# A change to a kernel

A Trainium2 kernel in raw Bass. Each change is traced through the code before it is run; then its result is given, and at the end why.

## The inputs

From the reference program:

~~~python
kernel_name = 'mk_decoder_postln_d1_seqx_r4_97d4a1'
~~~

The reference program's inputs, by name, type and shape:

~~~text
x: float32 [32, 128, 1024]
ctx_4096: float32 [32, 128, 1024]
L0_attn_wq: float32 [1024, 1024]
L0_attn_wk: float32 [256, 1024]
L0_attn_wv: float32 [256, 1024]
L0_attn_wo: float32 [1024, 1024]
L0_xattn_weight: float32 [128, 128, 3]
L0_ffn_A: float32 [8, 16, 1024]
L0_ffn_B: float32 [8, 1024, 16]
L0_ffn_Wr: float32 [8, 1024]
L0_ffn_br: float32 [8]
~~~

## The kernel

This version passes the check below. Parts that the changes do not touch are left out, as marked.

~~~python
from contextlib import ExitStack
import numpy as np
import concourse.bass as bass
from concourse import mybir
F32 = mybir.dt.float32
F32R = mybir.dt.float32r
ALU = mybir.AluOpType
ACT = mybir.ActivationFunctionType
AX = mybir.AxisListType
B, S, D = 32, 128, 1024
P = 128
KT = D // P
HEADS, KVH, DH = 32, 8, 32
# ... lines 14 to 17 left out
HALF = DH // 2
BANK = 512
KV = KVH * DH
NG = 3
SLOTS = NG * KT
R, H = 16, 8
HR = H * R
LOWW = HR + H
FFN_SCALE = float(H) * 2.0
# ... lines 27 to 29 left out
TAPS = 3
SIM_PAD = 16
SIM_TABLE = (0, 0, 1, 2, 2)
RUNS = [(-(-S * m // TAPS), S * (m + 1) // TAPS) for m in range(TAPS)]
EDGES = [RUNS[m][1] for m in range(TAPS - 1)]
assert [SIM_TABLE[2 * e + k] for e in range(2) for k in range(TAPS)] == \
    [(TAPS * c + k) // S for c in EDGES for k in range(TAPS)]
def after(t, per, k):
    return t * per + k
def arrivals(t, par):
    return (t - par) * (16 // 2) + 16
def wait(eng, sem, count):
    if isinstance(count, int) and count <= 0:
        return
    eng.wait_ge(sem, count)
def valid(t):
    return not isinstance(t, int) or 0 <= t < B
def at_step(t, n):
    return isinstance(t, int) and t == n
def steps(eng, step, first, last, lead, tail):
    lo, hi = first + lead, last - tail + 1
    assert lo % 2 == 0 and hi % 2 == 0
    for t in range(first, lo):
        step(t, t % 2)
    with eng.Fori(lo // 2, hi // 2) as i:
        step(i * 2, 0)
        step(i * 2 + 1, 1)
    for t in range(hi, last + 1):
        step(t, t % 2)
def later_weights(weights):
    hi, lo = (weights[:, part * NG * KT * BANK:(part + 1) * NG * KT * BANK] for part in range(2))
    both = weights[:].rearrange("p (l m) -> p l m", l=2)
    rest = KT * D + D
    return (both[:, :, 0:KT * D].rearrange("p l (t n) -> p l t n", t=KT),
            hi[:, rest:rest + KT * 2 * LOWW].rearrange("p (t l n) -> p t l n", t=KT, l=2),
            both[:, :, KT * D:rest],
            lo[:, rest:rest + 2 * TAPS * P].rearrange("p (l n) -> p l n", l=2))
def build(nc, xT, x, ctx_in, wqkv, wo, wx, wa, wb, br, rope, mask, ident, out):
    ot_dram = nc.dram_tensor("ot_scratch", [B, P, D], F32, kind="Internal").ap()
    cs_dram = nc.dram_tensor("cs_scratch", [B, 4, BANK], F32, kind="Internal").ap()
    sim_dram = nc.dram_tensor("sim_scratch", [B, len(SIM_TABLE), D + SIM_PAD], F32, kind="Internal").ap()
    with ExitStack() as both:
        weights = both.enter_context(nc.sbuf_tensor("weights", [P, 2 * NG * KT * BANK], F32R))
        raw = both.enter_context(nc.sbuf_tensor("raw", [P, 2, D], F32))
        halves = both.enter_context(nc.sbuf_tensor("halves", [P, 2, 2, KT, S], F32R))
        wo_ps = [both.enter_context(nc.psum_tensor(f"wo_ps{n}", [P, BANK], F32)) for n in range(2)]
        xn0 = both.enter_context(nc.sbuf_tensor("xn0", [P, D], F32))
        handoff = (
            xn0, [both.enter_context(nc.semaphore(f"xn_in{n}")) for n in range(2)],
            [both.enter_context(nc.semaphore(f"o_in{n}")) for n in range(2)],
            both.enter_context(nc.semaphore("o_hi")),
            both.enter_context(nc.semaphore("o_lo")),
            both.enter_context(nc.semaphore("wo_done")),
            [both.enter_context(nc.semaphore(f"ot_out{n}")) for n in range(NU)],
            both.enter_context(nc.semaphore("ot_read")),
            both.enter_context(nc.semaphore("sim_made")),
            both.enter_context(nc.semaphore("sim_out")),
            (raw[:, 0, 0:D // 4], raw[:, 0, D // 4:BANK], raw[:, 0, BANK:D]))
        with ExitStack() as ctx:
            part1(nc, ctx, weights, raw, halves, wo_ps, handoff, xT, ctx_in, wqkv, wo, wx, wa, wb,
                  rope, mask, ident, x, ot_dram, cs_dram, sim_dram)
        with ExitStack() as ctx:
            part2(nc, ctx, weights, raw, halves, wo_ps, handoff, x, br, ident, ot_dram, sim_dram, out)
def part1(nc, ctx, weights, raw, halves, wo_ps, handoff, xT, ctx_in, wqkv, wo, wx, wa, wb,
          rope, mask, ident, x, ot_dram, cs_dram, sim_dram):
    def sb(name, shape, dt=F32):
        return ctx.enter_context(nc.sbuf_tensor(name, shape, dt))
    def ps(name):
        return ctx.enter_context(nc.psum_tensor(name, [P, BANK], F32))
    def sem(name):
        return ctx.enter_context(nc.semaphore(name))
# ... lines 101 to 105 left out
    mask_t = sb("mask_t", [P, S])
    id_t = sb("id_t", [P, P])
    ones = sb("ones", [P, 32])
    rot1 = sb("rot1", [P, 2, BANK])
    rot2 = sb("rot2", [P, 2, BANK])
# ... lines 111 to 114 left out
    kt = sb("kt", [P, NU, 2, BANK], F32R)
    sm = sb("sm", [P, 2, BANK])
    smin = sb("smin", [P, 2, NI])
    pexp = sb("pexp", [P, 2, BANK])
    psum_row = sb("psum_row", [P, 2, NI])
    prec = sb("prec", [P, 2, NI])
    pn = sb("pn", [P, 2, BANK])
    pt = sb("pt", [P, NU, NI, NJ, S])
    ot = sb("ot", [P, NU, BANK])
# ... lines 124 to 126 left out
    csum = sb("csum", [P, BANK])
    qkv_ps = wo_ps + [ps("qkv_ps2")]
# ... lines 129 to 171 left out
    LAST = B + 1
    LEAD, TAIL = 4, 4
    PERIOD = SLOTS // NC
    ADDS = 1 + 2 * NU
# ... lines 176 to 183 left out
    HD = D // 2
# ... lines 185 to 190 left out
    wo_sb, wa_sb, wb_sb, wx_sb = later_weights(weights)
    LATER = KT + 3
    BY_POOL = (1, 4, 8, 9)
    HA = KT // 2 * LOWW
# ... lines 195 to 197 left out
    def later_parts(n):
# ... lines 199 to 201 left out
        if n == KT + 1:
            return [(src, wb_sb[:, 0], wb_sb[:, 1])]
        k = slice((n - KT) // 2 * KT // 2, ((n - KT) // 2 + 1) * KT // 2)
        half = (src[:, 0:HA].rearrange("p (t n) -> p t n", n=LOWW), wa_sb[:, k, 0], wa_sb[:, k, 1])
        return [half, (src[:, HA:HA + TAPS * P], wx_sb[:, 0], wx_sb[:, 1])] if n == KT else [half]
    def later_done(eng, n):
        by = n in BY_POOL
        wait(eng, later_lo[by], sum((m in BY_POOL) == by for m in range(n + 1)))
# ... lines 210 to 213 left out
    def _(sp):
# ... lines 215 to 221 left out
        def load_later(n):
# ... lines 223 to 231 left out
            dst, arrived = landing[lands(n)], later_in[lands(n)]
            if n < KT:
                sp.dma_start(dst, wo[:, n, :]).then_inc(arrived, 16)
            elif n == KT + 1:
                sp.dma_start(dst, wb).then_inc(arrived, 16)
            else:
                sp.dma_start(dst[:, 0:HA], wa[:, (n - KT) // 2 * HA:((n - KT) // 2 + 1) * HA]).then_inc(arrived, 16)
            if n == KT:
                sp.dma_start(dst[:, HA:HA + TAPS * P], wx).then_inc(arrived, 16)
# ... lines 241 to 247 left out
        def load_sums():
# ... lines 249 to 251 left out
            for dst, at, width in ((sqs, 0, QD + 1), (nbs, D, QD)):
                sp.dma_start(dst, bass.AP(tensor=sums.tensor, offset=sums.offset + at,
# ... lines 254 to 263 left out
        for n in range(PIECES):
            wait(sp, w_lo, n - STAGES + 1)
            sp.dma_start(stage(n), wqkv[n // GP, :, (n % GP) * WK:(n % GP + 1) * WK, :]).then_inc(w_in[n % STAGES], 16)
            if n == PIECES - 1:
                sp.dma_start(rope_t[:], rope).then_inc(consts_in, 16)
                sp.dma_start(mask_t[:], mask).then_inc(consts_in, 16)
                sp.dma_start(id_t[:], ident).then_inc(consts_in, 16)
# ... lines 271 to 273 left out
        def step(t, par):
# ... lines 275 to 287 left out
            if at_step(t, LAST):
                store_own()
            if valid(b) and not at_step(b, B - 1):
                wait(sp, ot_read, after(b, NU, 2))
                sp.dma_start(ot_dram[b, :, BANK:D], ot[:, 1]).then_inc(ot_out[1], 16)
# ... lines 293 to 307 left out
            if valid(a):
                wait(sp, ot_read, after(a, NU, 1))
                sp.dma_start(ot_dram[a, :, 0:BANK], ot[:, 0]).then_inc(ot_out[0], 16)
            if at_step(t, B - 1):
                load_later(4)
        steps(sp, step, 0, LAST, LEAD, TAIL)
# ... lines 314 to 316 left out
    def _(pe):
        def project(t, par, g, k):
# ... lines 319 to 324 left out
            for n, (xl, wl) in enumerate(((0, 0), (0, 1), (1, 0))):
                mm = pe.matmul(qkv_ps[g][:], xs[:, par, xl, k], w_sb[:, wl, g, k],
                               start=(k == 0 and n == 0), stop=(k == KT - 1 and n == 2))
            if k == KT - 1:
                mm.then_inc(qkv_done, 1)
        def turn_k(t, u):
# ... lines 331 to 337 left out
            for i in range(NI):
                mm = pe.transpose(turn_ps[:, i * P:(i + 1) * P], kx[:, u, i], id_t[:])
            mm.then_inc(kx_turned, 1)
        def turn_q(t, u, half):
            wait(pe, roped, after(t, ADDS, 2 + 2 * u + half))
            if half == 1:
# ... lines 344 to 350 left out
            for n in range(NJ):
                tile = half * NJ + n
                mm = pe.transpose(turn_ps[:, n * P:(n + 1) * P], qn[u][:, tile * P:(tile + 1) * P], id_t[:])
            mm.then_inc(q_turned, 1)
        def score(a, c):
# ... lines 356 to 359 left out
            for pair in range(2):
                tile, keys = 2 * j + pair, slice(pair * 2 * P, (pair + 1) * 2 * P)
                for part in range(2):
                    mm = pe.matmul(s_ps[:, keys], qt[:, u, tile * P:(tile + 1) * P], kt[:, u, part, keys],
                                   start=(part == 0), stop=(part == 1))
            mm.then_inc(scored, 1)
        def turn_p(a, c):
            wait(pe, scaled, after(a, NC, c + 1))
            wait(pe, pt_read, after(a, NC, c - 1))
            for i in range(NI):
                mm = pe.transpose(pt_ps[c % 2][:, i * P:(i + 1) * P], pn[:, c % 2, i * P:(i + 1) * P], id_t[:])
            mm.then_inc(p_turned, 1)
        def weigh(a, par, u):
            wait(pe, pt_read, after(a, NC, NJ * (u + 1)))
            wait(pe, ot_read, after(a, NU, u))
            for i in range(NI):
                g = NI * u + i
                mm = pe.matmul(o_ps[32 * i:32 * i + 32, :], v_t[:, par, g * DH:(g + 1) * DH],
                               pt[:, u, i].rearrange("p j s -> p (j s)"), start=True, stop=True,
                               tile_position=(0, 32 * i))
            mm.then_inc(pv_done, 1)
        def sum_ctx(t):
# ... lines 382 to 387 left out
            for m in range(4):
                src = (sq, nb)[m // 2]
                mm = pe.matmul(turn_ps[32 * m:32 * m + 32, :], ones[:], src[:, (m % 2) * BANK:(m % 2 + 1) * BANK],
                               start=True, stop=True, tile_position=(0, 32 * m))
            mm.then_inc(summed, 1)
        def project_out(n, k):
# ... lines 394 to 399 left out
            for m, (ol, wl) in enumerate(((0, 0), (0, 1), (1, 0))):
                mm = pe.matmul(wo_ps[n][:], halves[:, 0, ol, k], wo_sb[:, wl, k, n * BANK:(n + 1) * BANK],
                               start=(k == 0 and m == 0), stop=(k == KT - 1 and m == 2))
            if k == KT - 1:
                mm.then_inc(wo_done, 1)
        def step(t, par):
# ... lines 406 to 450 left out
        steps(pe, step, 0, LAST, LEAD, TAIL)
    @block.vector
    def _(dve):
        dve.memset(ones[:], 1.0).then_inc(set_up, 1)
        for n in range(PIECES):
            dve.wait_ge(w_hi, n + 1)
            dve.tensor_tensor(w_piece(n, 1), stage(n), w_piece(n, 0).bitcast(F32), ALU.subtract).then_inc(w_lo, 1)
        def rotate(t, par, g):
            r = (par + g) % 2
            src, width = qkv_ps[g], KV if g == 0 else BANK
# ... lines 461 to 463 left out
            added = after(t, ADDS, 1) if g == 2 else after(t - 1, ADDS, 3 + 2 * g)
            wait(dve, roped, added)
# ... lines 466 to 469 left out
            dve.tensor_tensor(o1, q3, cos, ALU.mult)
            for z in range(2):
                sin = tab[:, 1, 0, z * HALF:(z + 1) * HALF].unsqueeze(1).broadcast_to([P, heads, HALF])
                ins = dve.tensor_tensor(o2[:, :, z * HALF:(z + 1) * HALF],
                                        q3[:, :, (1 - z) * HALF:(2 - z) * HALF], sin, ALU.mult)
            if g == 0:
                wait(dve, pv_done, after(t - 2, NU, NU))
                ins = dve.tensor_copy(v_t[:, par], src[:, KV:2 * KV])
            ins.then_inc(rope_read, 1)
        def low_q(t, u, half):
            wait(dve, qt_hi, after(t, TURNS, 2 * u + half + 1))
            lo = qt[ROWS:P, u, half * BANK:(half + 1) * BANK]
            dve.tensor_tensor(lo, turn_ps[ROWS:P, :], lo.bitcast(F32), ALU.subtract).then_inc(qt_lo, 1)
        def low_k(t, u):
            wait(dve, kt_hi, after(t, NU, u + 1))
            dve.tensor_tensor(kt[:, u, 1], turn_ps[:], kt[:, u, 0].bitcast(F32), ALU.subtract).then_inc(kt_lo, 1)
        def mask_min(a, c):
# ... lines 487 to 489 left out
            for i in range(NI):
                ins = dve.tensor_tensor_reduce(sm[:, c % 2, i * P:(i + 1) * P], s_ps[:, i * P:(i + 1) * P],
                                               mask_t[:], 1.0, 3e38, ALU.add, ALU.min, smin[:, c % 2, i:i + 1])
            ins.then_inc(masked, 1)
# ... lines 494 to 502 left out
        def low_later(n):
            dve.wait_ge(later_hi, n + 1)
            for src, hi, lo in later_parts(n):
                ins = dve.tensor_tensor(lo, src, hi.bitcast(F32), ALU.subtract)
            ins.then_inc(later_lo[0], 1)
# ... lines 508 to 512 left out
        def cosine(m):
# ... lines 514 to 517 left out
            dve.tensor_tensor(value, norm[:, 0:QD], norm[:, m:QD + m], ALU.mult).then_inc(cos_step, 1)
            dve.wait_ge(cos_step, 3 + m)
            dve.tensor_tensor(value, value, total, ALU.mult).then_inc(sim_made, 1)
        dve.wait_ge(consts_in, 48)
        def step(t, par):
            a, b = t - 1, t - 2
            if at_step(t, 0):
# ... lines 525 to 527 left out
                dve.tensor_tensor(xs[:, 1, 1], xraw[:, 1], xs[:, 1, 0].bitcast(F32), ALU.subtract).then_inc(x_lo, 2)
# ... lines 529 to 569 left out
            if at_step(t, LAST):
# ... lines 571 to 574 left out
        steps(dve, step, 0, LAST, LEAD, TAIL)
    @block.scalar
    def _(act):
        def high_x(t, par):
            wait(act, x_in[par], arrivals(t, par))
            wait(act, qkv_done, after(t - 2, NG, NG))
            nc.scalar.copy(xs[:, par, 0], xraw[:, par]).then_inc(x_hi, 1)
# ... lines 582 to 585 left out
        def high_q(t, u, half):
            wait(act, q_turned, after(t, TURNS, 2 * u + half + 1))
            wait(act, scored, after(t - 1, NC, NJ * (u + 1)))
            nc.scalar.copy(qt[:, u, half * BANK:(half + 1) * BANK], turn_ps[:]).then_inc(qt_hi, 1)
        def high_k(t, u):
            wait(act, kx_turned, after(t, NU, u + 1))
            wait(act, scored, after(t - 1, NC, NJ * (u + 1)))
            nc.scalar.copy(kt[:, u, 0], turn_ps[:]).then_inc(kt_hi, 1)
        def exponent(a, c):
# ... lines 595 to 597 left out
            for i in range(NI):
                ins = nc.scalar.activation(pexp[:, c % 2, i * P:(i + 1) * P], sm[:, c % 2, i * P:(i + 1) * P],
                                           ACT.Exp, bias=smin[:, c % 2, i:i + 1], scale=-1.0,
                                           accum_out=psum_row[:, c % 2, i:i + 1])
            ins.then_inc(expd, 1)
        def read_ot(a, u):
# ... lines 604 to 608 left out
            nc.scalar.copy(ot_last if at_step(a, B - 1) and u == 1 else ot[:, u], o_ps[:]).then_inc(ot_read, 1)
        def read_sums(t):
            wait(act, summed, after(t, 1, 1))
            wait(act, cs_out, after(t, 16, 0))
            nc.scalar.copy(csum[:], turn_ps[:]).then_inc(cs_read, 1)
        def high_later(n):
# ... lines 615 to 618 left out
            for src, hi, _ in parts:
                ins = nc.scalar.copy(hi, src)
            ins.then_inc(later_hi, 1)
        high_x(0, 0)
        for n in range(PIECES):
            act.wait_ge(w_in[n % STAGES], 16 * (n // STAGES + 1))
            nc.scalar.copy(w_piece(n, 0), stage(n)).then_inc(w_hi, 1)
# ... lines 626 to 631 left out
        def high_out(t):
            act.wait_ge(o_in[t], 16)
            act.wait_ge(qkv_done, after(B - 2 + t, NG, NG))
            nc.scalar.copy(halves[:, t, 0].rearrange("p t s -> p (t s)"), raw[:, t]).then_inc(o_hi, 1)
        def step(t, par):
# ... lines 637 to 687 left out
        steps(act, step, 0, LAST, LEAD, TAIL)
    @block.gpsimd
    def _(pool):
        def low_x(t, par, half):
            k = slice(half * KT // 2, (half + 1) * KT // 2)
            wait(pool, x_hi, after(t, 1, 1))
            pool.tensor_tensor(xs[:, par, 1, k], xraw[:, par, k], xs[:, par, 0, k].bitcast(F32),
                               ALU.subtract).then_inc(x_lo, 1)
        def neighbour(t, half):
            lo, hi = half * HD, min((half + 1) * HD, D - 1)
            wait(pool, c_in, after(t, 16, 16))
            wait(pool, summed, after(t - 1, 1, 1))
            pool.tensor_tensor(nb[:, lo:hi], ctx_t[:, lo:hi], ctx_t[:, lo + 1:hi + 1], ALU.mult).then_inc(nb_done, 1)
        def add_k(t, par):
# ... lines 702 to 704 left out
            for u in range(NU):
                cols = slice(u * P, (u + 1) * P)
                one, two = (rot[:, r, cols].rearrange("p (a i d) -> p a i d", a=2, d=DH) for rot in (rot1, rot2))
                for copy in range(2):
                    ins = pool.tensor_tensor(diagonal(kx[:, u].rearrange("p i c -> p (i c)"), copy), one, two, ALU.add)
            ins.then_inc(roped, 1)
        def add_q(t, par, u, half):
            r = (par + 1 + u) % 2
            cols = slice(half * BANK // 2, (half + 1) * BANK // 2)
            wait(pool, rope_read, after(t, NG, 2 + u))
            wait(pool, q_turned, after(t - 1, TURNS, 2 * u + half + 1))
            one, two = (rot[:, r, cols].rearrange("p (n c) -> p n c", c=ROWS).unsqueeze(2)
                        .broadcast_to([P, NJ, 2, ROWS]) for rot in (rot1, rot2))
            pool.tensor_tensor(qn[u][:, half * BANK:(half + 1) * BANK].rearrange("p (n x c) -> p n x c", x=2, c=ROWS),
                               one, two, ALU.add).then_inc(roped, 1)
        def scale(a, c):
            wait(pool, inverted, after(a, NC, c + 1))
            wait(pool, p_turned, after(a, NC, c - 1))
            pool.tensor_tensor(pn[:, c % 2].rearrange("p (i s) -> p i s", i=NI),
                               pexp[:, c % 2].rearrange("p (i s) -> p i s", i=NI),
                               prec[:, c % 2].unsqueeze(2).broadcast_to([P, NI, S]), ALU.mult).then_inc(scaled, 1)
# ... lines 726 to 730 left out
        def low_later(n):
            pool.wait_ge(later_hi, n + 1)
            for src, hi, lo in later_parts(n):
                ins = pool.tensor_tensor(lo, src, hi.bitcast(F32), ALU.subtract)
            ins.then_inc(later_lo[1], 1)
        def low_out(t, half):
            cols = slice(half * HD, (half + 1) * HD)
            pool.wait_ge(o_hi, t + 1)
            hi, lo = (halves[:, t, part].rearrange("p t s -> p (t s)")[:, cols] for part in range(2))
            pool.tensor_tensor(lo, raw[:, t, cols], hi.bitcast(F32), ALU.subtract).then_inc(o_lo, 1)
        def step(t, par):
# ... lines 742 to 773 left out
            if at_step(t, LAST):
# ... lines 775 to 777 left out
        steps(pool, step, 0, LAST, LEAD, TAIL)
# ... lines 779 to 782 left out
def diagonal(blocks, copy):
    return bass.AP(tensor=blocks.tensor, offset=blocks.offset + copy * 2 * DH,
                   ap=[list(blocks.ap[0]), [2 * P, 2], [P + DH, 2], [1, DH]])
def part2(nc, ctx, weights, raw, halves, wo_ps, handoff, x, br, ident, ot_dram, sim_dram, out):
    def sb(name, shape, dt=F32):
        return ctx.enter_context(nc.sbuf_tensor(name, shape, dt))
    def ps(name):
        return ctx.enter_context(nc.psum_tensor(name, [P, BANK], F32))
    def sem(name):
        return ctx.enter_context(nc.semaphore(name))
    wo_sb, wa_sb, wb_sb, wx_sb = later_weights(weights)
    wx_sb = wx_sb.rearrange("p l (k o) -> p l k o", k=TAPS)
    PB = 3
# ... lines 796 to 803 left out
    prod = sb("prod", [P, PB, BANK])
    prods = sb("prods", [P, PB, 2, BANK], F32R)
    late = sb("late", [P, 2, 2, D])
    xt = sb("xt", [P, 2, KT, S], F32R)
    br_t = sb("br_t", [P, H])
    id_t = sb("id2_t", [P, P])
    lowhi = sb("lowhi", [P, LOWW])
    low = sb("low", [P, LOWW])
# ... lines 812 to 815 left out
    grec = sb("grec", [P, 1])
    gated = sb("gated", [P, HR])
    lt = sb("lt", [P, 2, S], F32R)
    power = sb("power", [P, 1])
    stats = [sb(f"stats{n}", [P, 2, 6]) for n in range(3)]
    mv = [sb(f"mv{n}", [P, 2]) for n in range(3)]
    var = [sb(f"var{n}", [P, 1]) for n in range(3)]
    rstd = [sb(f"rstd{n}", [P, 1]) for n in range(3)]
    nmean3 = sb("nmean3", [P, 1])
    shift3 = sb("shift3", [P, 1])
    x2, res = late[:, 0], late[:, 1]
    conv_ps = [ps("conv_ps0"), ps("conv_ps1")]
    ffn_ps = [ps("ffn_ps0"), ps("ffn_ps1")]
    consts_in = sem("consts2_in")
    set_up = sem("set_up2")
    att_in = [sem("att_in0"), sem("att_in1")]
    added = [sem(f"added{n}") for n in range(3)]
    counted = [sem(f"counted{n}") for n in range(3)]
    averaged = [sem(f"averaged{n}") for n in range(3)]
    var_done = [sem(f"var_done{n}") for n in range(3)]
    rstd_done = [sem(f"rstd_done{n}") for n in range(3)]
    normed = [sem(f"normed{n}") for n in range(3)]
    prod_done = sem("prod_done")
    prod_hi = sem("prod_hi")
    prod_lo = sem("prod_lo")
    conv_done = sem("conv_done")
    x2_turned = sem("x2_turned")
    xt_hi = sem("xt_hi")
    xt_lo = sem("xt_lo")
    low_done = sem("low_done")
    low_step = sem("low_step")
    gate_in = sem("gate_in")
    gate_done = sem("gate_done")
    gated_done = sem("gated_done")
    low_turned = sem("low_turned")
    lt_hi = sem("lt_hi")
    lt_lo = sem("lt_lo")
    ffn_done = sem("ffn_done")
    held = sem("held2")
    shifted = sem("shifted")
    stored = [sem("stored0"), sem("stored1")]
    LAST = B + 2
    LEAD, TAIL = 6, 5
    UNITS = 2 * TAPS
    SLOTS2 = 2 * KT
# ... lines 861 to 866 stand in the diff
    @block.sync
    def _(sp):
        def load_o(t, par):
            wait(sp, o_lo, after(t - 2, 2, 2))
            sp.dma_start(oraw[:, par], ot_dram[t]).then_inc(o_in[par], 16)
        def load_xn(t, par):
            wait(sp, added[0], after(t - 2, 2, 2))
            sp.dma_start(xn[par][:], x[t]).then_inc(xn_in[par], 16)
        def load_att(t, h):
            cols = slice(h * BANK, (h + 1) * BANK)
            wait(sp, prod_done, after(t - 1, UNITS, TAPS * (h + 1)))
            for (first, last), row in zip(RUNS, (0, 2, 3)):
                sp.dma_start(att[first:last, :, cols],
                             sim_dram[t, row, cols].unsqueeze(0).unsqueeze(0).broadcast_to([last - first, TAPS, BANK])
                             ).then_inc(att_in[h], 16)
            rows = sim_dram[t, 0:TAPS, cols]
            both_edges = bass.AP(tensor=rows.tensor, offset=rows.offset, ap=[[2 * (D + SIM_PAD), 2]] + [list(d) for d in rows.ap])
            sp.dma_start(att[EDGES[0]:EDGES[1] + 1:EDGES[1] - EDGES[0], :, cols], both_edges).then_inc(att_in[h], 16)
        sp.wait_ge(sim_made, 2)
        for n, shift in ((0, 1), (1, 1), (3, 0), (4, 0)):
            sp.dma_start(sim_row(sim_dram, n, shift), right).then_inc(sim_out, 16)
        sp.dma_start(id_t[:], ident).then_inc(consts_in, 16)
        sp.dma_start(br_t[:], br).then_inc(consts_in, 16)
        def step(t, par):
            if at_step(t, 0):
                sp.wait_ge(ot_read, NU * B)
                sp.dma_start(ot_dram[B - 1, :, BANK:D], ot_last).then_inc(ot_out[1], 16)
                sp.wait_ge(sim_out, 16 * 7)
                load_att(0, 0)
                load_att(0, 1)
                for u in range(NU):
                    sp.wait_ge(ot_out[u], 16 * B)
            if valid(t + 2):
                load_o(t + 2, par)
            if valid(t + 1):
                load_xn(t + 1, 1 - par)
            if valid(t) and not at_step(t, 0):
                load_att(t, 0)
            if valid(t - 3):
                wait(sp, normed[2], after(t - 3, 1, 1))
                sp.dma_start(out[t - 3], res[:, 1 - par]).then_inc(stored[1 - par], 16)
            if valid(t) and not at_step(t, 0):
                load_att(t, 1)
        steps(sp, step, 0, LAST, LEAD, TAIL)
        for par in range(2):
            sp.wait_ge(stored[par], 16 * B // 2)
    @block.tensor
    def _(pe):
        def project(t, par, n, k):
            if n == 0 and k == 0:
                wait(pe, o_lo, after(t, 2, 2))
            if k == 0:
                wait(pe, added[0], after(t - 1, 2, n + 1))
            for m, (ol, wl) in enumerate(((0, 0), (0, 1), (1, 0))):
                mm = pe.matmul(wo_ps[n][:], os_t[:, par, ol, k], wo_sb[:, wl, k, n * BANK:(n + 1) * BANK],
                               start=(k == 0 and m == 0), stop=(k == KT - 1 and m == 2))
            if k == KT - 1:
                mm.then_inc(wo_done, 1)
        def convolve(t, m):
            h, k = divmod(m, TAPS)
            wait(pe, prod_lo, after(t, UNITS, m + 1))
            if k == 0:
                wait(pe, added[1], after(t - 1, 2, h + 1))
            for n, (wl, xl) in enumerate(((0, 0), (1, 0), (0, 1))):
                mm = pe.matmul(conv_ps[h][:], wx_sb[:, wl, k], prods[:, m % PB, xl],
                               start=(k == 0 and n == 0), stop=(k == TAPS - 1 and n == 2))
            mm.then_inc(conv_done, 1)
        def turn_x2(t, par, n):
# ... lines 935 to 961 stand in the diff
            o, c, f, z = t, t - 1, t - 2, t - 3
            for s in range(SLOTS2):
                if valid(f) and s + SLOTS2 in conv_at(f):
                    convolve(f, conv_at(f).index(s + SLOTS2))
                if valid(c) and s in conv_at(c):
                    convolve(c, conv_at(c).index(s))
                if valid(z) and s == 2:
                    expand(z)
                if valid(f):
                    if s in (9, 10):
                        turn_x2(f, par, s - 9)
                    if s == 13:
                        reduce_rank(f)
                    if s == 15:
# ... lines 976 to 982 stand in the diff
        dve.memset(x1[:, :, 0:1], 0.0).then_inc(set_up, 1)
        dve.memset(x1[:, :, D + 1:D + 2], 0.0).then_inc(set_up, 1)
        def add(t, par, n, half):
            cols = slice(half * BANK, (half + 1) * BANK)
            if n == 0:
                wait(dve, wo_done, after(t, 2, half + 1))
                if half == 0:
                    wait(dve, xn_in[par], arrivals(t, par))
                dst = yz[:, 0, cols]
                ins = dve.tensor_tensor(dst, wo_ps[half][:], xn[par][:, cols], ALU.add)
            elif n == 1:
                wait(dve, conv_done, after(t, UNITS, TAPS * (half + 1)))
                dst = yz[:, 1, cols]
                ins = dve.tensor_tensor(dst, conv_ps[half][:], x1[:, par, 1 + half * BANK:1 + (half + 1) * BANK], ALU.add)
            else:
# ... lines 998 to 1004 stand in the diff
            dve.wait_ge(added[n], after(t, 2, half + 1))
            dve.bn_stats(stats[n][:, half], src[:, half * BANK:(half + 1) * BANK]).then_inc(counted[n], 1)
        def average(t, n):
            dve.wait_ge(counted[n], after(t, 2, 2))
            dve.sem_inc(held)
            dve.bn_aggr(mv[n][:], stats[n][:]).then_inc(averaged[n], 1)
            dve.wait_ge(averaged[n], after(t, 1, 1))
            if n == 2:
                dve.tensor_scalar(nmean3[:], mv[n][:, 0:1], -1.0, None, ALU.mult)
            dve.tensor_scalar(var[n][:], mv[n][:, 1:2], LN_EPS, None, ALU.add).then_inc(var_done[n], 1)
        def normalise(t, par, n):
            src = yz[:, n]
            dst = (x1[:, par, 1:D + 1], x2[:, par])[n]
            wait(dve, rstd_done[n], after(t, 1, 1))
            dve.tensor_scalar(dst, src, mv[n][:, 0:1], rstd[n][:], ALU.subtract, ALU.mult).then_inc(normed[n], 1)
        def multiply(t, par, m):
            h, k = divmod(m, TAPS)
            if k == 0:
                wait(dve, att_in[h], after(t, 64, 64))
            wait(dve, prod_lo, after(t, UNITS, m - PB + 1))
            if m == 0:
                dve.wait_ge(normed[0], after(t, 1, 1))
            dve.tensor_tensor(prod[:, m % PB], att[:, k, h * BANK:(h + 1) * BANK],
                              x1[:, par, h * BANK + k:h * BANK + k + BANK], ALU.mult).then_inc(prod_done, 1)
# ... lines 1029 to 1042 stand in the diff
            dve.tensor_reduce(nmax[:], logit[:], AX.X, ALU.max, negate=True).then_inc(gate_in, 1)
        def gate_low(t):
            wait(dve, gate_done, after(t, 1, 1))
            dve.reciprocal(grec[:], gsum[:]).then_inc(low_step, 1)
            dve.wait_ge(low_step, after(t, LOWCHAIN, 4))
            dve.scalar_tensor_tensor(gated[:].rearrange("p (h r) -> p h r", h=H),
                                     low[:, 0:HR].rearrange("p (h r) -> p h r", h=H), grec[:],
                                     gate[:].unsqueeze(2).broadcast_to([P, H, R]),
# ... lines 1051 to 1057 stand in the diff
                add(c, 1 - par, 0, 1)
                count(c, 0, 1)
                average(c, 0)
            if valid(f):
                add(f, par, 1, 1)
            if valid(c):
                normalise(c, 1 - par, 0)
                multiply(c, 1 - par, 0)
            if valid(f):
                count(f, 1, 1)
            if valid(z):
                add(z, 1 - par, 2, 0)
            if valid(f):
                average(f, 1)
            if valid(z):
                count(z, 2, 0)
            if valid(c):
                multiply(c, 1 - par, 1)
            if valid(f):
                normalise(f, par, 1)
            if valid(z):
                add(z, 1 - par, 2, 1)
                count(z, 2, 1)
            if valid(c):
                multiply(c, 1 - par, 2)
            if valid(f):
                low_x2(f, 0)
            if valid(z):
                average(z, 2)
            if valid(f):
                low_x2(f, 1)
            if valid(t):
                add(t, par, 0, 0)
            if valid(c):
                multiply(c, 1 - par, 3)
            if valid(t):
                count(t, 0, 0)
            if valid(c):
                multiply(c, 1 - par, 4)
                add(c, 1 - par, 1, 0)
            if valid(f):
                route(f)
            if valid(c):
                multiply(c, 1 - par, 5)
            if valid(f):
                gate_low(f)
            if valid(c):
# ... lines 1105 to 1111 stand in the diff
            wait(act, o_in[par], arrivals(t, par))
            wait(act, wo_done, after(t - 2, 2, 2))
            nc.scalar.copy(os_t[:, par, 0].rearrange("p t s -> p (t s)"), oraw[:, par]).then_inc(o_hi, 1)
        def high_prod(t, m):
            wait(act, prod_done, after(t, UNITS, m + 1))
            wait(act, conv_done, after(t, UNITS, m - PB + 1))
            nc.scalar.copy(prods[:, m % PB, 0], prod[:, m % PB]).then_inc(prod_hi, 1)
        def high_x2(t, n):
# ... lines 1120 to 1126 stand in the diff
            nc.scalar.activation(gate[:], logit[:], ACT.Exp, bias=nmax[:], accum_out=gsum[:]).then_inc(gate_done, 1)
# ... lines 1128 to 1134 stand in the diff
            nc.scalar.activation(res[:, par], y3[:], ACT.Identity, bias=shift3[:], scale=rstd[2][:]).then_inc(normed[2], 1)
        def step(t, par):
            c, f, z = t - 1, t - 2, t - 3
            early = not at_step(t, 0) and not at_step(t, 1)
            if valid(t + 1) and early:
                high_o(t + 1, 1 - par)
            if valid(c):
                high_prod(c, 0)
                high_prod(c, 1)
            if valid(f):
                high_x2(f, 0)
            if valid(c):
                high_prod(c, 2)
            if at_step(t, 1):
                high_o(2, 0)
            if valid(f):
                high_x2(f, 1)
            if valid(c):
                high_prod(c, 3)
            if valid(z):
                normalise3(z, 1 - par)
            if valid(c):
                high_prod(c, 4)
            if valid(f):
                gates(f)
            if valid(c):
# ... lines 1161 to 1167 stand in the diff
            cols = slice(half * D // 2, (half + 1) * D // 2)
            wait(pool, o_hi, after(t, 1, 1))
            hi, lo = (os_t[:, par, part].rearrange("p t s -> p (t s)")[:, cols] for part in range(2))
            pool.tensor_tensor(lo, oraw[:, par, cols], hi.bitcast(F32), ALU.subtract).then_inc(o_lo, 1)
        def invert_root(t, n):
            wait(pool, var_done[n], after(t, 1, 1))
            wait(pool, normed[n], after(t - 1, 1, 1))
            pool.tensor_tensor(rstd[n][:], var[n][:], power[:], ALU.pow).then_inc(rstd_done[n], 1)
            if n == 2:
                pool.wait_ge(rstd_done[n], after(t, 1, 1))
                pool.tensor_tensor(shift3[:], nmean3[:], rstd[n][:], ALU.mult).then_inc(shifted, 1)
        def low_prod(t, m):
            wait(pool, prod_hi, after(t, UNITS, m + 1))
            pool.tensor_tensor(prods[:, m % PB, 1], prod[:, m % PB], prods[:, m % PB, 0].bitcast(F32),
                               ALU.subtract).then_inc(prod_lo, 1)
        pool.wait_ge(set_up, 3)
        def step(t, par):
            c, f, z = t - 1, t - 2, t - 3
            if valid(c):
                invert_root(c, 0)
            early = not at_step(t, 0) and not at_step(t, 1)
            if valid(t + 1) and early:
                low_o(t + 1, 1 - par, 0)
            if valid(c):
                low_prod(c, 0)
            if valid(f):
                invert_root(f, 1)
            if valid(c):
                low_prod(c, 1)
            if valid(t + 1) and early:
                low_o(t + 1, 1 - par, 1)
            if valid(c):
                low_prod(c, 2)
            if at_step(t, 1):
                low_o(2, 0, 0)
                low_o(2, 0, 1)
            if valid(z):
                invert_root(z, 2)
# ... lines 1206 to 1212 stand in the diff
    cos = np.concatenate([np.cos(angle)] * 2, axis=1)
    sin = np.concatenate([-np.sin(angle), np.sin(angle)], axis=1)
    scale = np.array([-float(DH) ** -0.5, 1.0])
    tab = scale[None, :, None, None] * np.stack([cos, sin], axis=1)[:, None]
    return np.ascontiguousarray(tab.astype(np.float32).reshape(S, 2, 2, 1, DH))
def kernel(**inputs):
    import concourse.bacc as bacc
    from concourse.bass_utils import run_bass_kernel_spmd
    f = {k: np.asarray(v) for k, v in inputs.items()}
    heads = (NU, NI, NJ, DH)
    q = f["L0_attn_wq"].reshape(*heads, D).transpose(0, 2, 1, 3, 4).reshape(D, D)
    cols = np.concatenate([f["L0_attn_wk"], f["L0_attn_wv"], q]).reshape(NG, BANK, KT, P)
    low = np.concatenate([f["L0_ffn_A"].reshape(HR, D), f["L0_ffn_Wr"]]).reshape(LOWW, KT, P)
    keys = np.arange(S)
    arrays = {
        "xT": f["x"].reshape(B, S, KT, P).transpose(0, 3, 2, 1),
        "x": f["x"],
        "ctx": f["ctx_4096"],
        "wqkv": cols.transpose(0, 3, 2, 1),
        "wo": f["L0_attn_wo"].reshape(D, *heads).transpose(2, 4, 1, 3, 0).reshape(P, KT, D),
        "wx": f["L0_xattn_weight"].transpose(1, 2, 0).reshape(S, TAPS * S),
        "wa": low.transpose(2, 1, 0).reshape(P, KT * LOWW),
        "wb": f["L0_ffn_B"].transpose(0, 2, 1).reshape(HR, D),
        "br": np.broadcast_to(f["L0_ffn_br"], (P, H)),
        "rope": rope_tables(),
        "mask": np.where(keys[None, :] > keys[:, None], np.float32(MASKED), np.float32(0.0)),
        "ident": np.eye(P, dtype=np.float32),
    }
    arrays = {f"in_{k}": np.ascontiguousarray(v) for k, v in arrays.items()}
    nc = bacc.Bacc("TRN2", target_bir_lowering=False, num_devices=1)
    args = [nc.dram_tensor(k, v.shape, mybir.dt.from_np(v.dtype), kind="ExternalInput").ap()
            for k, v in arrays.items()]
    out = nc.dram_tensor("out", (B, S, D), F32, kind="ExternalOutput").ap()
    build(nc, *args, out)
    r = run_bass_kernel_spmd(nc, [arrays], core_ids=[0])
    return r.results[0]["out"]
~~~

## The check

Each version is built for the chip and then run in the instruction-level simulator with its race detector on. The run must end, and the outputs must be finite and agree with the reference within bounds. A version can fail by a data race, a semaphore race, a deadlock, NaN or inf, wrong values, a read of memory that it has not written, or a refusal by the build. The simulator fills memory that was never written with NaN and refuses most reads of bytes that still belong to an earlier tile.

## Change 1, to the kernel above

~~~diff
--- before.py
+++ after.py
@@ -861,6 +861,8 @@
     CONV_AT = (8, 10, 12, 14, 15, 17)
     FIRST_CONV_AT = (11, 13, 15, 17, 18, 20)
     LOWCHAIN = 4
+    def ffn_place(t):
+        return wo_ps if at_step(t, B - 1) else ffn_ps
     def conv_at(t):
         return FIRST_CONV_AT if at_step(t, 0) else CONV_AT
     block = ctx.enter_context(nc.Block())
@@ -935,27 +937,28 @@
             if at_step(t, 0) and n == 0:
                 pe.wait_ge(consts_in, 32)
             wait(pe, normed[1], after(t, 1, 1))
-            wait(pe, added[2], after(t - 1, 2, n + 1))
+            if not at_step(t, B - 1):
+                wait(pe, added[2], after(t - 1, 2, n + 1))
             for k in range(NJ):
                 c = (n * NJ + k) * P
-                mm = pe.transpose(ffn_ps[n][:, k * P:(k + 1) * P], x2[:, par, c:c + P], id_t[:])
+                mm = pe.transpose(ffn_place(t)[n][:, k * P:(k + 1) * P], x2[:, par, c:c + P], id_t[:])
             mm.then_inc(x2_turned, 1)
         def reduce_rank(t):
             wait(pe, xt_lo, after(t, 2, 2))
             for k in range(KT):
                 for xl in range(2):
-                    mm = pe.matmul(ffn_ps[0][:, 0:2 * LOWW], xt[:, xl, k],
+                    mm = pe.matmul(ffn_place(t)[0][:, 0:2 * LOWW], xt[:, xl, k],
                                    wa_sb[:, k].rearrange("p l n -> p (l n)"),
                                    start=(k == 0 and xl == 0), stop=(k == KT - 1 and xl == 1))
             mm.then_inc(low_done, 1)
         def turn_low(t):
             wait(pe, gated_done, after(t, 1, 1))
-            pe.transpose(ffn_ps[1][:, 0:S], gated[:], id_t[:]).then_inc(low_turned, 1)
+            pe.transpose(ffn_place(t)[1][:, 0:S], gated[:], id_t[:]).then_inc(low_turned, 1)
         def expand(t):
             wait(pe, lt_lo, after(t, 1, 1))
             for n in range(2):
                 for m, (ll, wl) in enumerate(((0, 0), (0, 1), (1, 0))):
-                    mm = pe.matmul(ffn_ps[n][:], lt[:, ll], wb_sb[:, wl, n * BANK:(n + 1) * BANK],
+                    mm = pe.matmul(ffn_place(t)[n][:], lt[:, ll], wb_sb[:, wl, n * BANK:(n + 1) * BANK],
                                    start=(m == 0), stop=(m == 2))
                 mm.then_inc(ffn_done, 1)
         def step(t, par):
@@ -976,7 +979,22 @@
                         turn_low(f)
                 if valid(o) and not at_step(o, 0):
                     project(o, par, s // KT, s % KT)
-        steps(pe, step, 0, LAST, LEAD, TAIL)
+        steps(pe, step, 0, B - 1, LEAD, TAIL - 3)
+        convolve(B - 2, 5)
+        expand(B - 3)
+        for m in range(UNITS):
+            convolve(B - 1, m)
+            if m == 1:
+                turn_x2(B - 2, 0, 0)
+                turn_x2(B - 2, 0, 1)
+        reduce_rank(B - 2)
+        turn_x2(B - 1, 1, 0)
+        turn_low(B - 2)
+        turn_x2(B - 1, 1, 1)
+        expand(B - 2)
+        reduce_rank(B - 1)
+        turn_low(B - 1)
+        expand(B - 1)
     @block.vector
     def _(dve):
         dve.memset(power[:], -0.5).then_inc(set_up, 1)
@@ -998,7 +1016,7 @@
                 wait(dve, ffn_done, after(t, 2, half + 1))
                 wait(dve, normed[2], after(t - 1, 1, 1))
                 dst = y3[:, cols]
-                ins = dve.scalar_tensor_tensor(dst, ffn_ps[half][:], FFN_SCALE, x2[:, par, cols], ALU.mult, ALU.add)
+                ins = dve.scalar_tensor_tensor(dst, ffn_place(t)[half][:], FFN_SCALE, x2[:, par, cols], ALU.mult, ALU.add)
             ins.then_inc(added[n], 1)
         def count(t, n, half):
             src = y3 if n == 2 else yz[:, n]
@@ -1029,14 +1047,14 @@
         def low_x2(t, n):
             wait(dve, xt_hi, after(t, 2, n + 1))
             dst = xt[:, :, n * NJ:(n + 1) * NJ].rearrange("p l t s -> p l (t s)")
-            dve.tensor_tensor(dst[:, 1], ffn_ps[n][:], dst[:, 0].bitcast(F32), ALU.subtract).then_inc(xt_lo, 1)
+            dve.tensor_tensor(dst[:, 1], ffn_place(t)[n][:], dst[:, 0].bitcast(F32), ALU.subtract).then_inc(xt_lo, 1)
         def route(t):
             if at_step(t, 0):
                 dve.wait_ge(consts_in, 32)
             wait(dve, low_done, after(t, 1, 1))
-            dve.tensor_copy(lowhi[:], ffn_ps[0][:, LOWW:2 * LOWW]).then_inc(low_step, 1)
+            dve.tensor_copy(lowhi[:], ffn_place(t)[0][:, LOWW:2 * LOWW]).then_inc(low_step, 1)
             dve.wait_ge(low_step, after(t, LOWCHAIN, 1))
-            dve.tensor_tensor(low[:], ffn_ps[0][:, 0:LOWW], lowhi[:], ALU.add).then_inc(low_step, 1)
+            dve.tensor_tensor(low[:], ffn_place(t)[0][:, 0:LOWW], lowhi[:], ALU.add).then_inc(low_step, 1)
             dve.wait_ge(low_step, after(t, LOWCHAIN, 2))
             dve.tensor_tensor(logit[:], low[:, HR:LOWW], br_t[:], ALU.add).then_inc(low_step, 1)
             dve.wait_ge(low_step, after(t, LOWCHAIN, 3))
@@ -1051,7 +1069,7 @@
                                      ALU.mult, ALU.mult).then_inc(gated_done, 1)
         def low_lt(t):
             wait(dve, lt_hi, after(t, 1, 1))
-            dve.tensor_tensor(lt[:, 1], ffn_ps[1][:, 0:S], lt[:, 0].bitcast(F32), ALU.subtract).then_inc(lt_lo, 1)
+            dve.tensor_tensor(lt[:, 1], ffn_place(t)[1][:, 0:S], lt[:, 0].bitcast(F32), ALU.subtract).then_inc(lt_lo, 1)
         def step(t, par):
             c, f, z = t - 1, t - 2, t - 3
             if valid(c):
@@ -1105,7 +1123,44 @@
                 count(c, 1, 0)
             if valid(f):
                 low_lt(f)
-        steps(dve, step, 0, LAST, LEAD, TAIL)
+        steps(dve, step, 0, B - 1, LEAD, TAIL - 3)
+        def finish(t):
+            for half in range(2):
+                add(t, t % 2, 2, half)
+                count(t, 2, half)
+            average(t, 2)
+        add(B - 1, 1, 0, 1)
+        count(B - 1, 0, 1)
+        average(B - 1, 0)
+        add(B - 2, 0, 1, 1)
+        normalise(B - 1, 1, 0)
+        for m in range(PB):
+            multiply(B - 1, 1, m)
+        count(B - 2, 1, 1)
+        average(B - 2, 1)
+        multiply(B - 1, 1, 3)
+        normalise(B - 2, 0, 1)
+        multiply(B - 1, 1, 4)
+        low_x2(B - 2, 0)
+        multiply(B - 1, 1, 5)
+        low_x2(B - 2, 1)
+        add(B - 1, 1, 1, 0)
+        count(B - 1, 1, 0)
+        finish(B - 3)
+        add(B - 1, 1, 1, 1)
+        count(B - 1, 1, 1)
+        average(B - 1, 1)
+        route(B - 2)
+        normalise(B - 1, 1, 1)
+        gate_low(B - 2)
+        low_x2(B - 1, 0)
+        low_lt(B - 2)
+        low_x2(B - 1, 1)
+        finish(B - 2)
+        route(B - 1)
+        gate_low(B - 1)
+        low_lt(B - 1)
+        finish(B - 1)
     @block.scalar
     def _(act):
         def high_o(t, par):
@@ -1120,7 +1175,7 @@
             wait(act, x2_turned, after(t, 2, n + 1))
             wait(act, low_done, after(t - 1, 1, 1))
             nc.scalar.copy(xt[:, 0, n * NJ:(n + 1) * NJ].rearrange("p t s -> p (t s)"),
-                           ffn_ps[n][:]).then_inc(xt_hi, 1)
+                           ffn_place(t)[n][:]).then_inc(xt_hi, 1)
         def gates(t):
             wait(act, gate_in, after(t, 1, 1))
             wait(act, gated_done, after(t - 1, 1, 1))
@@ -1128,7 +1183,7 @@
         def high_lt(t):
             wait(act, low_turned, after(t, 1, 1))
             wait(act, ffn_done, after(t - 1, 2, 2))
-            nc.scalar.copy(lt[:, 0], ffn_ps[1][:, 0:S]).then_inc(lt_hi, 1)
+            nc.scalar.copy(lt[:, 0], ffn_place(t)[1][:, 0:S]).then_inc(lt_hi, 1)
         def normalise3(t, par):
             wait(act, shifted, after(t, 1, 1))
             wait(act, stored[par], arrivals(t, par) - 16)
@@ -1161,7 +1216,20 @@
                 high_prod(c, 5)
             if valid(f):
                 high_lt(f)
-        steps(act, step, 0, LAST, LEAD, TAIL)
+        steps(act, step, 0, B - 1, LEAD, TAIL - 3)
+        for m in range(UNITS):
+            high_prod(B - 1, m)
+            if m in (2, 3):
+                high_x2(B - 2, m - 2)
+        normalise3(B - 3, 1)
+        gates(B - 2)
+        high_x2(B - 1, 0)
+        high_lt(B - 2)
+        high_x2(B - 1, 1)
+        gates(B - 1)
+        high_lt(B - 1)
+        normalise3(B - 2, 0)
+        normalise3(B - 1, 1)
     @block.gpsimd
     def _(pool):
         def low_o(t, par, half):
@@ -1206,7 +1274,16 @@
             if valid(c):
                 for m in range(3, UNITS):
                     low_prod(c, m)
-        steps(pool, step, 0, LAST, LEAD, TAIL)
+        steps(pool, step, 0, B - 1, LEAD, TAIL - 3)
+        invert_root(B - 1, 0)
+        for m in range(UNITS):
+            low_prod(B - 1, m)
+            if m == 0:
+                invert_root(B - 2, 1)
+        invert_root(B - 3, 2)
+        invert_root(B - 1, 1)
+        invert_root(B - 2, 2)
+        invert_root(B - 1, 2)
 def rope_tables():
     inv = np.float32(1.0) / np.float32(10000.0) ** (np.arange(0, DH, 2, dtype=np.float32) / np.float32(DH))
     angle = np.arange(S, dtype=np.float32)[:, None] * inv[None, :].astype(np.float32)
~~~

### Trace

1. Hunks in order.
 - `ffn_place(t)` gives `wo_ps` for t = B-1 as a Python int, otherwise `ffn_ps`.
 - PE: `turn_x2` skips its `added[2]` wait for t = 31. `turn_x2`, `reduce_rank`, `turn_low` and `expand` write through `ffn_place`.
 - PE: `steps` now ends at B-1 with tail 1, followed by a hand-written list.
 - DVE: `add(…,2,…)`, `low_x2`, `route` and `low_lt` read through `ffn_place`. `steps` is shortened, and a hand list with `finish` follows.
 - ACT: `high_x2` and `high_lt` read through `ffn_place`. `steps` is shortened, with a hand list.
 - Pool: `steps` is shortened, with a hand list. SP is unchanged at 0..B+2.

2. Loop bounds. B = 32, LAST = 34, LEAD = 6, TAIL = 5. The four shortened engines call `steps(…, 0, 31, 6, 2)`: lo = 6, hi = 31-2+1 = 30. Both are even, so the asserts hold. `Fori(3, 15)` covers t = 6..29, and t = 30 and 31 are unrolled with ints. SP has hi = 34-5+1 = 30, as before. In the loop t is not an int, so `at_step` is false and `ffn_place` gives `ffn_ps`; f reaches at most 27 there. At t = 31, f = 29. So only the hand lists use `wo_ps` for this work.

3. What is complete at the end of step 31: o = 31, c = 30, f = 29, z = 28.
 - PE: `project(31, …)` over all slots. `CONV_AT` is (8, 10, 12, 14, 15, 17), so `convolve(30, 0..4)` have run and 17 spills to slot 1 of the next step. `expand(28)` has run, as have `turn_x2(29)`, `reduce_rank(29)` and `turn_low(29)`.
 - DVE: `add(31, …, 0, 0)`, `add(30, …, 1, 0)`, all six `multiply(30)`, `normalise(29, …, 1)`, `low_x2(29)`, `route(29)`, `gate_low(29)`, `low_lt(29)`, and `add(28, …, 2, 0/1)`.
 - ACT: `high_x2(29, 0/1)` and `normalise3(28)`.
 The lists have to supply the rest. PE starts with `convolve(B - 2, 5)` and `expand(B - 3)`, which matches this account.

4. Semaphore values at that point, with `after(t, per, k) = t * per + k`. `added[2]` gets two increments per t, so t = 0..28 leaves 58. `x2_turned` and `xt_hi` get two per t, and t = 0..29 leaves 60. `normed[1]` stands at 30, `low_done` at 30, `ffn_done` at 58.

5. Is `wo_ps` free when t = 31 moves into it? Its last readers are `add(31, 1, 0, 0)` and `add(31, 1, 0, 1)` on DVE. `turn_x2(31)` waits `normed[1]` ≥ 32, raised by `normalise(31, 1, 1)`. DVE waits `added[0]` ≥ 64 in `count(B - 1, 0, 1)` before reaching that. The reads are therefore complete, and the skipped `added[2]` wait is not needed for those banks. Closed by `dve.wait_ge(added[n], after(t, 2, half + 1))`.

6. Now the PE tail by hand. `convolve(30, 5)` needs `prod_lo` ≥ 186, available from step 31's Pool work. `expand(29)` needs `lt_lo` ≥ 30, given by `low_lt(29)` in step 31; it raises `ffn_done` to 60. `convolve(31, 0)` needs `prod_lo` ≥ 187 and `added[1]` ≥ 61; the second comes from `add(30, …, 1, 0)`. `convolve(31, 1)` needs 188. Both products come from `multiply(31, 1, 0/1)` through ACT and Pool, none of which waits on later PE work. After m == 1 comes `turn_x2(B - 2, 0, 0)`.

7. `turn_x2(30, 0, 0)`: `at_step(30, B - 1)` compares 30 with 31 and is false, so `wait(pe, added[2], after(t - 1, 2, n + 1))` remains. Its value is 29*2 + 1 = 59. It also needs `normed[1]` ≥ 31. Who raises `added[2]` from 58 to 59? Only `add(29, …, 2, 0)`, which is z work of the former step 32. In the new list it sits in `finish(B - 3)`.

8. DVE's list up to `finish(B - 3)`: `add(31,1,0,1)`, count, average, `add(30,0,1,1)`, `normalise(31,1,0)`, `multiply` 0..2, `count(30,1,1)`, `average(30,1)`, `multiply` 3, `normalise(30,0,1)` (raising `normed[1]` to 31), `multiply` 4, then `low_x2(B - 2, 0)`. The last begins `wait(dve, xt_hi, after(t, 2, n + 1))`, value 30*2 + 1 = 61, while `xt_hi` is 60. `finish(B - 3)` comes after both `low_x2(B - 2, …)` calls and `add(31, 1, 1, 0)`.

9. Who raises `xt_hi` to 61? ACT's `high_x2(30, 0)`, after `high_prod(31, 2)` in its list. It waits `x2_turned` ≥ 61, which only `turn_x2(30, 0, 0)` on PE raises. The cycle is:
 - PE at `turn_x2(30, 0, 0)` needs `added[2]` ≥ 59, from DVE's `finish(29)`.
 - DVE is at `low_x2(30, 0)`, ahead of `finish(29)` in its queue, and needs `xt_hi` ≥ 61.
 - ACT is at `high_x2(30, 0)` and needs `x2_turned` ≥ 61, from PE.
 Each engine runs its own stream and stops at an unmet semaphore wait, so none can pass.

10. Could an off-by-one dissolve the cycle? The former step order had `add(z, …, 2, 0)` and `add(z, …, 2, 1)` before `low_x2(f, 0)`, with z = f-1. That is what satisfied this wait in every earlier step: at t = 31, `turn_x2(29)` waits 57, given by `add(28, …, 2, 0)`. For f = 30 the matching z is 29. Step 31 covers z = 28 only, and no other engine increments `added[2]`. The count of 58 stands.

11. Does anything stop the run before this? DVE's `multiply(31, 1, 4)` waits `prod_lo` ≥ 188, i.e. Pool's `low_prod(31, 1)`. Pool's `invert_root(30, 1)` between products needs `var_done[1]` ≥ 31, and DVE supplies that in `average(30, 1)` before it needs product 1 back: `multiply` 3 waits only 187, from `low_prod(31, 0)`, which precedes the root. ACT reaches `high_prod(31, 2)` after `conv_done` ≥ 186, given by `convolve(30, 5)`. All three engines therefore arrive at the cycle.

12. Remaining places, briefly. Reuse of `yz[:, 1]` by `add(31, 1, 1, 0)` follows `low_x2(30)`, whose wait implies `normed[1]` ≥ 31. Reuse of `gated` by `gate_low(31)` follows `low_done` ≥ 32, raised on PE after `turn_low(30)`; the Trainium skill's TensorE page states that matmuls complete in program order. `y3` is guarded by `normed[2]`. The operands keep engine, dtype and bank size, and no memory grows. No earlier race shows.

13. Weighing. The `wo_ps` takeover for t = 31 is ordered. The fault is the t = 30 turn still waiting for t = 29's third addition, which DVE now issues after consuming that turn. It does not depend on timing. The forecast is a hang in the tail, with PE, ACT and DVE waiting on each other.

Verdict before the run: it deadlocks (chance of passing: 2 in 100).

### Result

The version deadlocked.

~~~text
DeadlockException: Deadlock detected!
simulate(): machine quiescent with 21 timeline(s) still parked — deadlock:
  core 0 I-5363: parked on SemWait { wait: SyncWait { sync_type: semaphore, id: 179, ant_name: Some("normed2"), wait_mode: sem_ge_imm, wait_value: Some(30), wait_reg: None }, receive_overhead_ns: 0 }
  core 0 I-6452: parked on SemWait { wait: SyncWait { sync_type: semaphore, id: 164, ant_name: Some("added2"), wait_mode: sem_ge_imm, wait_value: Some(59), wait_reg: None }, receive_overhead_ns: 29 }
  core 0 I-7349: parked on SemWait { wait: SyncWait { sync_type: semaphore, id: 185, ant_name: Some("xt_hi"), wait_mode: sem_ge_imm, wait_value: Some(61), wait_reg: None }, receive_overhead_ns: 7 }
[cut]
~~~

## Trying a fix

Step 9 found the cycle: `added2` at 59 is PE's wait and `xt_hi` at 61 is DVE's. `normed2` at 30 is SP waiting to store t = 29, a consequence; the rest is cut. The repair must issue `finish(B - 3)` before `low_x2(B - 2, 0)`.

~~~diff
--- before.py
+++ after.py
@@ -1142,4 +1142,5 @@
         normalise(B - 2, 0, 1)
         multiply(B - 1, 1, 4)
+        finish(B - 3)
         low_x2(B - 2, 0)
         multiply(B - 1, 1, 5)
@@ -1147,5 +1148,4 @@
         add(B - 1, 1, 1, 0)
         count(B - 1, 1, 0)
-        finish(B - 3)
         add(B - 1, 1, 1, 1)
         count(B - 1, 1, 1)
~~~

`finish(B - 3)` needs only `ffn_done` at 59 and 60, from `expand(B - 3)` ahead of the blocked turn, and `normed[2]` at 29, from step 31. It then raises `added[2]` to 60, freeing both turns. Pool's tail needs nothing new before its products, and `x2[:, 1]` is still read before `normalise(B - 1, 1, 1)` overwrites it. The later waits recount without a cycle. The remaining risk is a race in the left-out lines or in the `wo_ps` takeover. Chance of passing: 88 in 100.

The patched version passed the check.

The run confirms that `finish(B - 3)` can run before the t = 30 split and that the later tail, t = 31 in `wo_ps` included, passes. The patch cures the fault; the patched version was not run on a chip. It keeps every other line of the change. The word "must" before the run was too strict: with the waits as they are, the cycle asks only that `add(B - 3, 1, 2, 0)` come before `low_x2(B - 2, 0)` and `add(B - 3, 1, 2, 1)` before `low_x2(B - 2, 1)`; the counts and the average of `finish(B - 3)` need not move. It gives up letting t = 29's third addition trail `low_x2(B - 2, …)` and `add(B - 1, 1, 1, 0)`.

## Why change 1 failed

The rule comes from the code: each engine's queue stops at an unmet wait, so a call that frees a buffer must not stand behind a call that consumes the buffer's next contents. In the passing kernel `add(z, …, 2, …)` stood before `low_x2(f, 0)` in each step. The Trainium skill's page on debugging hangs names unsatisfiable waits as a cause, so a chip would hang too (not run).

The trace in hindsight. The forecast was right, and steps 7 to 9 decided it. Step 1 is false on one number: it gives the shortened `steps` call on PE a tail of 1, while the code passes `TAIL - 3`, which is 2, as step 2 computes. Nothing later rests on the wrong number. The recount gives the same values: 29*2 = 58 for `added[2]`, 30*2 = 60 for `x2_turned` and `xt_hi`, and 186, 187 and 188 for `prod_lo`. The first result confirms that DVE got as far as `low_x2(B - 2, 0)`, as step 11 argued. That run did not reach step 5's ordering for t = 31 in `wo_ps` or step 12's reuses; the patched version ran through both and passed, which agrees with those steps.

To carry over. When a pipelined loop's last steps are rewritten as per-engine lists, take each buffer-release wait, find the one call that raises it to that value, and check that this call does not stand behind a consumer of the waiting instruction. If one iteration moves to spare banks, check that each iteration left on the old banks still gets its release in time in the new order: t = 31 was rightly moved, since `finish(B - 2)` stands behind `low_x2(B - 1, 1)`, but t = 30 stayed with the same fault.
